# A change to a kernel

A Trainium2 kernel in raw Bass. Each change is traced through the code before it is run; then its result is given, and at the end why.

## The inputs

From the reference program:

~~~python
kernel_name = 'mk_recurrent_d1_jaxref_r4_7fabcd'
_drawn_inputs = setup_inputs
def setup_inputs(seed: int=0):
    np.random.seed(seed)
    _w = jnp.asarray
    def _L0_attn_setup():
        import jax, jax.numpy as jnp
        import numpy as np
        B, S, D = (4, 512, 256)
        SCALE = 1.0 / np.sqrt(D)
        key = jax.random.key(seed)
        k1, k2, k3 = jax.random.split(key, 3)
        x = jax.random.normal(k1, (B, S, D), dtype=jnp.float32)
        bound = 1.0 / np.sqrt(D)
        W_qk = jax.random.uniform(k2, (D, D), minval=-bound, maxval=bound, dtype=jnp.float32)
        W_v = jax.random.uniform(k3, (D, D), minval=-bound, maxval=bound, dtype=jnp.float32)
        alibi_slope = jnp.full((1,), 0.5, dtype=jnp.float32)
        return {'x': x, 'W_qk': W_qk, 'W_v': W_v, 'alibi_slope': alibi_slope}
    _L0_attn_in = _L0_attn_setup()
    def _L0_ffn_setup():
        import math
        import jax, jax.numpy as jnp
        import numpy as np
        B, S, D, F, E = (8, 512, 256, 1024, 8)
        CAPACITY_FACTOR = 1.0
        key = jax.random.key(seed)
        k1, k2, k3, k4 = jax.random.split(key, 4)
        x = jax.random.normal(k1, (B, S, D), dtype=jnp.float32)
        Wr = jax.random.normal(k2, (D, E), dtype=jnp.float32) * (1.0 / math.sqrt(D))
        W1 = jax.random.normal(k3, (E, D, F), dtype=jnp.float32) * (1.0 / math.sqrt(D))
        W2 = jax.random.normal(k4, (E, F, D), dtype=jnp.float32) * (1.0 / math.sqrt(F))
        return {'x': x, 'Wr': Wr, 'W1': W1, 'W2': W2}
    _L0_ffn_in = _L0_ffn_setup()
    _d = {'L0_attn_x': _L0_attn_in['x'], 'L0_attn_W_qk': _L0_attn_in['W_qk'], 'L0_attn_W_v': _L0_attn_in['W_v'], 'L0_attn_alibi_slope': _L0_attn_in['alibi_slope'], 'L0_ffn_Wr': _L0_ffn_in['Wr'], 'L0_ffn_W1': _L0_ffn_in['W1'], 'L0_ffn_W2': _L0_ffn_in['W2']}
    _x0 = _d['L0_attn_x']
    _d['L0_attn_x'] = jax.random.normal(jax.random.fold_in(jax.random.key(seed), 1), (2, 2048, 256), dtype=_x0.dtype)
    del _x0
    return _d
def setup_inputs(seed=0):
    import zlib
    import numpy as np
    out = dict(_drawn_inputs(seed))
    spreads = {}
    factors = {'L0_attn_W_qk': 3.262}
    for name, (base, spread) in spreads.items():
        noise = np.random.default_rng([zlib.crc32(name.encode()), seed]).standard_normal(out[name].shape)
        drawn = base * np.exp(spread * noise) if base else spread * noise
        out[name] = jnp.asarray(drawn.astype(out[name].dtype))
    for name, factor in factors.items():
        out[name] = (out[name] * factor).astype(out[name].dtype)
    return out
~~~

## The kernel

This version passes the check below. Parts that the changes do not touch are left out, as marked.

~~~python
from contextlib import ExitStack
import concourse.bass as bass
from concourse import mybir
P = 128
B, S, D = 2, 2048, 256
E, F = 8, 1024
T = B * S
CAP = T // E
KD = D // P
NT = S // P
TILES = B * NT
GT = 4
GTOK = GT * P
NG = NT // GT
GROUPS = B * NG
NF = F // P
SJ = CAP // P
ROW = D + 8
PCOL, TCOL = 0, 1
NOWHERE = float(1 << 20)
PIECE = 512
WCOLS = KD * F
PIECES = WCOLS // PIECE
X_UP = 2.0 ** 2
ACC_DOWN = 2.0 ** -8 / X_UP
W_TOP = 14
E_TOP = 4
UNDO = 2.0 ** 8
SM_SCALE = 2.0 ** -4
P_UP = 2.0 ** 14
VCOLS = D + 2
EPS = 1e-5
HALVED = 6
SPLIT, QRY, VAL = -1, 0, KD
RANK = HALVED
UNITS = HALVED + 1
LATE = GROUPS - 1
REST = TILES - GT
HB = 4
NX = 3
LEAD = 2
SPLIT_AT = {1: (0, 1), 2: (2,), 3: (3,), 4: (4,), 5: (5,), 6: (6, 7)}
MAX_AT = {2: (0, 1), 3: (2, 3), 4: (4, 5), 5: (6, 7)}
# ... lines 44 to 47 left out
ALU = mybir.AluOpType
ACT = mybir.ActivationFunctionType
AX = mybir.AxisListType
def chunks(t):
    return t % NT // GT + 1 if 0 <= t < TILES else 0
def chunk_no(t, c):
    return sum(chunks(k) for k in range(t)) + c
def chunk_blocks(t, c):
    return GT if c < chunks(t) - 1 else t % GT + 1
def key_slot(b, g):
    return g if g else b * NG
def coming(t):
    return chunks(t + 1) if t + 1 != REST else 0
def left(t):
    return chunks(t - 1) if t != REST else 0
def unit_no(g, n):
    order = n if g < LATE else n - VAL if n >= VAL else GT + 1 + n - QRY
    return g * UNITS + order
def half_no(g, n):
    order = n if g < LATE else n - VAL if n >= VAL else GT + n - QRY
    return g * HALVED + order
def layer_kernel(nc, x, w_qk, w_v, slope, w_r, w_e, out, slots, rows, tops, gates):
    with ExitStack() as ctx:
        def sb(name, shape, dt=F32):
            return ctx.enter_context(nc.sbuf_tensor(name, shape, dt))
        def sem(name):
            return ctx.enter_context(nc.semaphore(name))
        ident = sb("ident", [P, P])
        before = sb("before", [P, P], F16)
# ... lines 77 to 79 left out
        bias = sb("bias", [P, S])
        slope_c = sb("slope_c", [P, 1])
# ... lines 82 to 92 left out
        bias_mul = sb("bias_mul", [P, 1])
# ... lines 94 to 96 left out
        xg = [sb(f"xg{k}", [P, GT, D]) for k in range(2)]
        so = [sb(f"so{k}", [P, GT, D]) for k in range(2)]
        xn = sb("xn", [P, GT, D])
# ... lines 100 to 105 left out
        note = [xnr[k][:, :, D:ROW] for k in range(NX)]
        stats = sb("stats", [P, GT, 6])
        mv = [sb(f"mv{k}", [P, GT, 2]) for k in range(2)]
# ... lines 109 to 114 left out
        rstd = [sb(f"rstd{k}", [P, GT]) for k in range(2)]
# ... lines 116 to 123 left out
        below = sb("below", [P, GT, E])
        lexp = sb("lexp", [P, GT, E])
        lsum = sb("lsum", [P, GT])
# ... lines 127 to 175 left out
        bank = [ctx.enter_context(nc.psum_tensor(f"bank{k}", [P, 512], F32)) for k in range(8)]
# ... lines 177 to 205 left out
        bias_made = sem("bias_made")
        masked = sem("masked")
        small_scaled = sem("small_scaled")
        small_hi = sem("small_hi")
        values_ready = sem("values_ready")
        ready = sem("ready")
        bias_raw = sem("bias_raw")
        pool_step = sem("pool_step")
        dve_step = sem("dve_step")
        var_made = sem("var_made")
        rstd_made = sem("rstd_made")
        xn_made = sem("xn_made")
        x_turned = sem("x_turned")
        xT_front = sem("xT_front")
        xT_rear = sem("xT_rear")
        xn_hi = sem("xn_hi")
        xn_lo = sem("xn_lo")
        aux_full = sem("aux_full")
        aux_read = sem("aux_read")
        hi_made = sem("hi_made")
        below_made = sem("below_made")
        lexp_made = sem("lexp_made")
        chosen_made = sem("chosen_made")
        prob_set = sem("prob_set")
# ... lines 230 to 271 left out
        def score_bank(t, n):
            return aux[n % 2] if t == REST else sc_ps[n % 2]
        def least(t):
            return cmin[:, t % 2, 0:1] if chunks(t) == 1 else rmin[:, t % 2:t % 2 + 1]
        def steps(t):
            return range(max(coming(t), chunks(t), left(t)))
        def last_step(t, c):
            return c == len(steps(t)) - 1
        def units_after(t, c):
            g, j = t // GT + 1, t % GT
            first, last = c == 0, last_step(t, c)
            late = [(0, RANK)] * (t == 0 and first)
            if g >= LATE:
                mine = []
            elif j == 0:
                mine = [QRY, QRY + 1] * last
            else:
                mine = [[VAL, VAL + 1], [VAL + 2, VAL + 3], [RANK]][j - 1] * first
            at, when = (1, last) if t // GT == NG else (GT - 2, last)
            later = [(g + 1, SPLIT)] * (j == at and when and g + 1 < LATE)
            end = {REST - 7: [SPLIT] * last,
                   REST - 5: [VAL, VAL + 1] * last,
                   REST - 4: [VAL + 2, VAL + 3] * first + [RANK] * last,
                   REST - 2: [QRY, QRY + 1] * last}.get(t, [])
            return late + [(g, n) for n in mine] + later + [(LATE, n) for n in end]
        FIRST_MAX, FIRST_SCALE, FIRST_SPLIT = (8, 9, 10, 11), 12, tuple(range(12, 20))
        SECOND_MAX = (22, 23, 24, 25, 25, 26, 26, 27)
        SECOND_LOAD = 20
        FIRST_ROWS = REST - 2
        def share(tiles, t):
            n = 2 * PIECES // len(tiles)
            at = [k for k in range(len(tiles)) if tiles[k] == t]
            return range(at[0] * n, (at[-1] + 1) * n) if at else ()
        def piece(q):
            return q // PIECES, slice(q % PIECES * PIECE, (q % PIECES + 1) * PIECE)
        def parts(g):
            return [slice(j, j + 1) for j in range(GT)] if g == 0 else [slice(0, GT)]
        def parts_to(g, j):
            return j + 1 if g == 0 else GT + g
        def turned_to(g):
            return ((g - 2) // NX + 1) * GT * 16
        def apart(eng):
            eng.sem_inc(passed, 1)
        @block.sync
        def _(sp):
# ... lines 317 to 321 left out
            def spread(e):
                sp.wait_ge(w_maxed, e + 1)
                sp.dma_start(tops[e, 0:2 * P].rearrange("(p m) -> p m", m=2), wmax[:, :]).then_inc(w_put, 16)
                sp.wait_ge(w_put, e * 16 + 16)
                sp.dma_start(wall[:, :], tops[e, 0:2 * P].partition_broadcast(P)).then_inc(w_spread, 16)
            def turn(g):
                at = key_slot(g // NG, g % NG)
                if g > NG:
                    sp.wait_ge(score_full, chunk_no(NT, 0))
                for j in range(GT):
                    sp.wait_ge(xn_lo, parts_to(g, j))
                    sp.dma_start_transpose(xT[:, at, j, :, :], halves[g % NX][:, j, :]).then_inc(xT_in[g % NX], 16)
            def group_out(g):
                k, n = g % 2, (g // 2 + 1) * 16
                sp.wait_ge(x_in[k], n)
                sp.dma_start(out_g[g], xg[k][:, :, :]).then_inc(out_first[k], 16)
                sp.dma_start(rows_g[g][:, :, 0:D], xg[k][:, :, :]).then_inc(rows_x[k], 16)
            def group_in(g):
                k, n = g % 2, (g // 2 + 1) * 16
                sp.wait_ge(xn_made, parts_to(g, GT - 1))
                sp.wait_ge(out_first[k], n)
                sp.wait_ge(rows_x[k], n)
                sp.dma_start(xg[k][:, :, :], x_g[g + 2]).then_inc(x_in[k], 16)
            def group_s(g):
                sp.wait_ge(s_made, g * GT + GT)
                sp.dma_start(rows_g[g][:, :, D:2 * D], so[g % 2][:, :, :]).then_inc(rows_s[g % 2], 16)
            def next_rows(e):
                k = e % 2
                if e >= 2:
                    sp.wait_ge(h_full, (e - 1) * NF)
                    sp.wait_ge(idx_made, e - 1)
                sp.dma_start(enote[k][:, :, :], slots_e[e][:, :, D:ROW]).then_inc(enote_in[k], 16)
                sp.dma_start_transpose(xeT[k][:, :, :], slots_r[e]).then_inc(xeT_in[k], 16)
            def next_weights(e):
                k = e % 2
                sp.wait_ge(w_lo, (e - 1) * 2 * PIECES)
                sp.dma_start(wraw[k][:, :, :], w_k[e]).then_inc(w_in[k], 16)
# ... lines 359 to 389 left out
            def gates_out(e):
                sp.wait_ge(gate_made, (e + 1) * SJ + 2 * SJ)
                sp.dma_start(gates_e[e], gate[:, :, :]).then_inc(gates_put, 16)
# ... lines 393 to 409 left out
        def _(pool):
            g_ = nc.gpsimd
            count = [0]
            def step(ins):
                count[0] += 1
                ins.then_inc(pool_step, 1)
            def settle():
                pool.wait_ge(pool_step, count[0])
# ... lines 418 to 441 left out
            def inverse(g):
                k = g % 2
                pool.wait_ge(var_made, g + 1)
                if g:
                    pool.wait_ge(rstd_made, g)
                step(g_.tensor_tensor(rec[:, :], var[k][:, :], power[:, :], ALU.pow))
                settle()
                step(g_.tensor_tensor(sq[:, :], rec[:, :], rec[:, :], ALU.mult))
                settle()
                step(g_.tensor_tensor(sqv[:, :], sq[:, :], var[k][:, :], ALU.mult))
                settle()
                step(g_.tensor_scalar(newton[:, :], sqv[:, :], -0.5, 1.5, ALU.mult, ALU.add))
                settle()
                g_.tensor_tensor(rstd[k][:, :], newton[:, :], rec[:, :], ALU.mult).then_inc(rstd_made, 1)
            def normed(g):
                pool.wait_ge(rstd_made, g + 1)
                pool.wait_ge(xn_lo, parts_to(g - 1, GT - 1))
                for j in range(GT):
                    last = g_.tensor_scalar(xn[:, j, :], xg[g % 2][:, j, :], mv[g % 2][:, j, 0:1],
                                            rstd[g % 2][:, j:j + 1], ALU.subtract, ALU.mult)
                last.then_inc(xn_made, 1)
            def route(g):
# ... lines 464 to 480 left out
                settle()
                step(g_.tensor_tensor(kept[:, :], far[:, :], keep[:, :], ALU.mult))
                settle()
                g_.tensor_scalar(slot_idx[g % NX][:, :], kept[:, :], NOWHERE, None, ALU.add).then_inc(slot_made, 1)
            inverse(0)
            inverse(1)
            pool.wait_ge(bias_made, 1)
            g_.affine_select(out=bias[:, S - P:S], in_=bias[:, S - P:S], compare_op=ALU.is_ge, fill=-3e38,
                             base=0, pattern=[[-1, P]], channel_multiplier=1).then_inc(masked, 1)
            pool.sem_inc(gate_made, 2 * SJ)
            pool.sem_inc(done_made, SJ)
            pool.sem_inc(put_over, 1)
            for g in range(GROUPS):
                k = g % NX
                if g == 0:
                    inverse(2)
                elif 3 <= g + 1 < GROUPS:
                    inverse(g + 1)
                    normed(g + 1)
                pool.wait_ge(xn_lo, parts_to(g, GT - 1))
                if g >= NX:
                    pool.wait_ge(slots_out[k], g // NX * GT * 16)
# ... lines 503 to 505 left out
                route(g)
                pool.wait_ge(prob_set, g + 1)
                pool.wait_ge(slot_made, g + 1)
                if g == 0:
# ... lines 510 to 514 left out
            def fetch(e, k, j):
                g_.indirect_dma_start(
                    back[k][j][:, :], None, rows[:, :],
                    bass.IndirectOffsetOnAxis(ap=get_idx[k][:, j:j + 1], axis=0)).then_inc(back_in[j], 16)
# ... lines 519 to 527 left out
            def put(e, k, j):
                pool.wait_ge(done_made, e * SJ + j + 1 + SJ)
                apart(pool)
                g_.indirect_dma_start(
                    out[:, :], bass.IndirectOffsetOnAxis(ap=put_idx[k][:, j:j + 1], axis=0),
                    back[k][j][:, 0:D], None, bounds_check=REST * P - 1, oob_is_err=False
                    ).then_inc(out_put[j], 16)
            def put_landed(e):
                for j in range(SJ):
                    pool.wait_ge(out_put[j], e * 16 + 16)
                pool.sem_inc(put_over, 1)
# ... lines 539 to 567 left out
            for j in range(2):
                pool.wait_ge(s_made, REST + j + 1)
                g_.tensor_tensor(last_s[:, j, :], last_s[:, j, :], last_g[:, j, :], ALU.mult).then_inc(last_product, 1)
                pool.wait_ge(last_product, j + 1)
                g_.tensor_tensor(last_s[:, j, :], last_s[:, j, :], last_in[:, j, :], ALU.add).then_inc(mixed_pool, 1)
            for j in range(SJ):
                pool.wait_ge(out_put[j], 16 * E)
        @block.vector
        def _(dve):
            v = nc.vector
            count = [0]
            def step(ins):
                count[0] += 1
                ins.then_inc(dve_step, 1)
                dve.wait_ge(dve_step, count[0])
            def norm_stats(g, tiles):
                k = g % 2
                dve.wait_ge(x_in[k], (g // 2 + 1) * 16)
                for j in tiles:
                    last = v.bn_stats(stats[:, j, :], xg[k][:, j, :])
                step(last)
            def norm_var(g):
                if g >= 2:
                    dve.wait_ge(xn_made, parts_to(g - 2, GT - 1))
                for j in range(GT):
                    last = v.bn_aggr(mv[g % 2][:, j, :], stats[:, j, :])
                step(last)
                v.tensor_scalar(var[g % 2][:, :], mv[g % 2][:, :, 1], EPS, None, ALU.add).then_inc(var_made, 1)
            def normed(g, j):
                dve.wait_ge(rstd_made, g + 1)
                if g:
                    dve.wait_ge(xn_hi, parts_to(g - 1, GT - 1))
                k = g % 2
                last = v.tensor_scalar(xn[:, j, :], xg[k][:, j, :], mv[k][:, j, 0:1], rstd[k][:, j:j + 1],
                                       ALU.subtract, ALU.mult)
                if g == 0 or j == GT - 1:
                    last.then_inc(xn_made, 1)
            def split(g):
                k = g % NX
                if g >= NX:
                    dve.wait_ge(slots_out[k], g // NX * GT * 16)
                    if g - NX < 2:
                        dve.wait_ge(x_turned, (g - NX) * 2 + 2)
                    else:
                        dve.wait_ge(xT_in[k], turned_to(g - NX))
                for j in parts(g):
                    dve.wait_ge(xn_hi, parts_to(g, j.start))
                    v.scalar_tensor_tensor(xn_l[k][:, j, :], xn[:, j, :], X_UP, xn_h[k][:, j, :],
                                           ALU.mult, ALU.subtract).then_inc(xn_lo, 1)
            def rear(g):
                dve.wait_ge(x_turned, 2 * g + 2)
                v.tensor_copy(xT[:, g, 2:4, :, :].rearrange("p j k t -> p (j k t)"), x_ps[1][:, :]
                              ).then_inc(xT_rear, 1)
# ... lines 621 to 627 left out
            def scales(top, exp, up, dn, bits=W_TOP):
                step(v.tensor_scalar(exp, top, 2.0 ** -100, None, ALU.max))
                step(v.tensor_scalar(exp.bitcast(I32), exp.bitcast(I32), 0x7F800000, None, ALU.bitwise_and))
                step(v.tensor_scalar(up.bitcast(I32), exp.bitcast(I32), float((2 * 127 + bits) << 23), -1.0,
                                     ALU.subtract, ALU.mult))
                step(v.tensor_scalar(dn.bitcast(I32), exp.bitcast(I32), float(bits << 23), None, ALU.subtract))
# ... lines 634 to 644 left out
            def query_weights():
                dve.wait_ge(small_hi, 1)
                v.scalar_tensor_tensor(wqk_l[:, :, :], wsmall[:, 0], small_up[:, 0:1], wqk_h[:, :, :],
                                       ALU.mult, ALU.subtract).then_inc(ready, 1)
            def value_weights():
                dve.wait_ge(small_hi, 2)
                v.scalar_tensor_tensor(wvr_l[:, :, D:D + E], wsmall[:, 2, :, 0:E], small_up[:, 2:3],
                                       wvr_h[:, :, D:D + E], ALU.mult, ALU.subtract)
                for k in range(KD):
                    dve.wait_ge(small_hi, 3 + k)
                    last = v.scalar_tensor_tensor(wvr_l[:, k, 0:D], tr_ps[k][:, 0:D], small_up[:, 1:2],
                                                  wvr_h[:, k, 0:D], ALU.mult, ALU.subtract)
                last.then_inc(values_ready, 1)
            def bias_table():
                dve.wait_ge(bias_raw, 1)
                dve.wait_ge(slope_in, 16)
                v.tensor_scalar(bias[:, :], bias[:, :], slope_c[:, 0:1], bias_mul[:, 0:1], ALU.mult, ALU.mult
                                ).then_inc(bias_made, 1)
            def unit(g, n):
                if n == SPLIT:
                    split(g)
                    return
                u = unit_no(g, n)
                a, at = aux[u % 2], key_slot(g // NG, g % NG)
                if n < HALVED:
                    dve.wait_ge(hi_made, half_no(g, n) + 1)
                if n < VAL:
                    v.scalar_tensor_tensor(qT_l[g % 2][:, n - QRY, :], a[:, :], ACC_DOWN, qT_h[g % 2][:, n - QRY, :],
                                           ALU.mult, ALU.subtract).then_inc(aux_read, 1)
                elif n < RANK:
                    j = n - VAL
                    v.scalar_tensor_tensor(v_l[:, at, j, :], a[:, 0:D], ACC_DOWN, v_h[:, at, j, 0:D],
                                           ALU.mult, ALU.subtract)
                    v.tensor_scalar(logits[:, j, :], a[:, D:D + E], logit_mul[:, 0:1], None, ALU.mult
                                    ).then_inc(aux_read, 1)
                    if j == GT - 1:
                        choose(g, u)
                else:
                    dve.wait_ge(aux_full, u + 1)
                    v.tensor_copy(counts[:, :, :], a[:, 0:(GT + 1) * E].rearrange("p (j e) -> p j e", e=E)
                                  ).then_inc(aux_read, 1)
            def choose(g, u):
                dve.wait_ge(aux_read, u + 1)
                if g:
                    dve.wait_ge(slot_made, g)
                step(v.tensor_reduce(lmax[:, :], logits[:, :, :], AX.X, ALU.max))
                v.tensor_tensor(below[:, :, :], logits[:, :, :], lmax[:, :].unsqueeze(2).to_broadcast([P, GT, E]),
                                ALU.subtract).then_inc(below_made, 1)
                dve.wait_ge(below_made, g + 1)
                step(v.scalar_tensor_tensor(key[:, :, :], below[:, :, :], 0.0, ranks[:, :, :],
                                            ALU.is_equal, ALU.mult))
                step(v.tensor_reduce(kmax[:, :], key[:, :, :], AX.X, ALU.max))
                v.tensor_tensor(chosen[:, :, :], key[:, :, :], kmax[:, :].unsqueeze(2).to_broadcast([P, GT, E]),
                                ALU.is_equal).then_inc(chosen_made, 1)
                v.tensor_scalar(limit[:, :], kmax[:, :], -float(CAP), float((E + 1) * CAP), ALU.mult, ALU.add)
                dve.wait_ge(lexp_made, g + 1)
                step(v.tensor_reduce(lsum[:, :], lexp[:, :, :], AX.X, ALU.add))
                v.reciprocal(note[g % NX][:, :, PCOL], lsum[:, :]).then_inc(prob_set, 1)
            def score(t, c):
                n, w, k = chunk_no(t, c), chunk_blocks(t, c) * P, t % 2
                lo = S - P - t % NT * P + c * GTOK
                dve.wait_ge(score_full, n + 1)
                last = v.tensor_tensor_reduce(sc[:, k, c * GTOK:c * GTOK + w], score_bank(t, n)[:, 0:w],
                                              bias[:, lo:lo + w], score_mul[:, 0:1], 3e38, ALU.add, ALU.min,
                                              cmin[:, k, c:c + 1])
                last.then_inc(score_read, 1)
                if c == chunks(t) - 1:
                    dve.wait_ge(score_read, n + 1)
                    if c:
                        v.tensor_reduce(rmin[:, k:k + 1], cmin[:, k, 0:c + 1], AX.X, ALU.min
                                        ).then_inc(least_made, 1)
                    else:
                        dve.sem_inc(least_made, 1)
            def low(t, c):
                n, w = chunk_no(t, c), chunk_blocks(t, c) * P
                cols = slice(c * GTOK, c * GTOK + w)
                dve.wait_ge(pT_hi, n + 1)
                v.scalar_tensor_tensor(pT_l[:, t % 2, cols], tr_ps[n % 2][:, 0:w], P_UP, pT_h[:, t % 2, cols],
                                       ALU.mult, ALU.subtract).then_inc(pT_lo, 1)
            def finish(t):
                k, g = t % 2, t // GT
# ... lines 726 to 739 left out
            def largest(buf, q):
                m, cols = piece(q)
                last = v.tensor_reduce(pmax[:, m, q % PIECES:q % PIECES + 1], buf[:, m, cols], AX.X, ALU.max,
                                       apply_absolute_value=True)
                if q == 2 * PIECES - 1:
                    step(last)
                    v.tensor_reduce(wmax[:, :], pmax[:, :, :], AX.X, ALU.max).then_inc(w_maxed, 1)
            def repeat_top(e):
                dve.wait_ge(w_turned, e - 1)
                step(v.tensor_reduce(wrow[:, :], w_turn, AX.X, ALU.max))
                v.tensor_copy(wrep[:, :], wrow[:, 0:1].to_broadcast([2, P])).then_inc(w_repeated, 1)
            def scale(e, k):
                if e < 2:
                    dve.wait_ge(w_spread, e * 16 + 16)
                    step(v.tensor_reduce(wtop[:, :], wall[:, :].rearrange("p (q m) -> p m q", m=2), AX.X, ALU.max))
                    scales(wtop[:, :], wexp[:, :], wup[k][:, :], wdn[:, :], E_TOP)
                else:
                    dve.wait_ge(w_told, e - 1)
                    scales(w_back, wexp[:, :], wup[k][:, :], wdn[:, :], E_TOP)
                v.tensor_scalar(ymul[k][:, :], wdn[:, 0:1], wdn[:, 1:2], 1.0 / X_UP, ALU.mult, ALU.mult
                                ).then_inc(w_scaled, 1)
            def split_low(buf, e, k, q):
                m, cols = piece(q)
                dve.wait_ge(w_hi, e * 2 * PIECES + q + 1)
                v.scalar_tensor_tensor(w_l[k][:, m, cols], buf[:, m, cols], wup[k][:, m:m + 1], w_h[k][:, m, cols],
                                       ALU.mult, ALU.subtract).then_inc(w_lo, 1)
            def take_rows(e):
                k = e % 2
                dve.wait_ge(enote_in[k], e // 2 * 16 + 16)
                dve.wait_ge(w_scaled, e + 1)
                if e:
                    dve.wait_ge(put_over, e)
                v.tensor_scalar(pk[k][:, :], enote[k][:, :, PCOL], ymul[k][:, 0:1], None, ALU.mult)
                v.tensor_scalar(get_idx[k][:, :], enote[k][:, :, TCOL], float(REST * P - 1), None, ALU.min)
                v.tensor_copy(put_idx[k][:, :], enote[k][:, :, TCOL]).then_inc(idx_made, 1)
            def hidden(m, f):
                dve.wait_ge(h_hi, m + 1)
                v.scalar_tensor_tensor(hid_l[:, f % HB, :], sc_ps[f % 2][:, :], 0.0, hid_h[:, f % HB, :],
                                       ALU.max, ALU.subtract).then_inc(h_lo, 1)
            split(0)
            query_weights()
            rear(0)
            norm_var(1)
            v.tensor_scalar(score_mul[:, :], small_dn[:, 0:1], -SM_SCALE * UNDO / X_UP, None, ALU.mult)
            v.tensor_scalar(value_mul[:, :], small_dn[:, 1:2], UNDO, None, ALU.mult)
            step(v.tensor_scalar(logit_mul[:, :], small_dn[:, 2:3], 1.0 / X_UP, None, ALU.mult))
            value_weights()
            for n in range(RANK):
                unit(0, n)
                if n == VAL - 1:
                    bias_table()
                if n == VAL:
                    dve.wait_ge(masked, 1)
                    score(0, 0)
                    for j in range(GT):
                        normed(1, j)
                if n == VAL + 1:
                    split(1)
            rear(1)
            def tile(t):
                for c in steps(t):
                    if c < coming(t):
                        score(t + 1, c)
                    if c < chunks(t):
                        low(t, c)
                    if c == left(t) - 1:
                        finish(t - 1)
                    for g, n in units_after(t, c):
                        unit(g, n)
# ... lines 809 to 866 left out
        def _(act):
            a_ = nc.scalar
            act.dma_start(xg[0][:, :, :], x_g[0]).then_inc(x_in[0], 16)
            act.dma_start(xg[1][:, :, :], x_g[1]).then_inc(x_in[1], 16)
            act.wait_ge(consts_made, 1)
            act.wait_ge(small_in, 48)
            act.dma_start(slots.rearrange("(k p) r -> p k r", p=P),
                          empty[:, :].unsqueeze(1).to_broadcast([P, T // P, ROW])).then_inc(slots_empty, 16)
            def split(g):
                k = g % NX
                if g >= NX:
                    act.wait_ge(slots_out[k], g // NX * GT * 16)
                    if g - NX < 2:
                        act.wait_ge(x_turned, (g - NX) * 2 + 2)
                    else:
                        act.wait_ge(xT_in[k], turned_to(g - NX))
                for j in parts(g):
                    act.wait_ge(xn_made, parts_to(g, j.start))
                    a_.activation(xn_h[k][:, j, :], xn[:, j, :], ACT.Copy, scale=X_UP).then_inc(xn_hi, 1)
            def unit(g, n):
                if n == RANK:
                    return
                if n == SPLIT:
                    split(g)
                    return
                u = unit_no(g, n)
                a, at = aux[u % 2], key_slot(g // NG, g % NG)
                act.wait_ge(aux_full, u + 1)
                if n < VAL:
                    a_.activation(qT_h[g % 2][:, n - QRY, :], a[:, :], ACT.Copy, scale=ACC_DOWN).then_inc(hi_made, 1)
                else:
                    a_.activation(v_h[:, at, n - VAL, 0:D], a[:, 0:D], ACT.Copy, scale=ACC_DOWN).then_inc(hi_made, 1)
                    if n == RANK - 1:
                        act.wait_ge(below_made, g + 1)
                        a_.activation(lexp[:, :, :], below[:, :, :], ACT.Exp).then_inc(lexp_made, 1)
            def probs(t, cs):
                k = t % 2
                act.wait_ge(least_made, t + 1)
                for c in cs:
                    cols = slice(c * GTOK, c * GTOK + chunk_blocks(t, c) * P)
                    a_.activation(sc[:, k, cols], sc[:, k, cols], ACT.Exp, bias=least(t), scale=-1.0
                                  ).then_inc(exp_made, 1)
            def high(t, c):
                n, w = chunk_no(t, c), chunk_blocks(t, c) * P
                act.wait_ge(turned, n + 1)
                a_.activation(pT_h[:, t % 2, c * GTOK:c * GTOK + w], tr_ps[n % 2][:, 0:w], ACT.Copy, scale=P_UP
                              ).then_inc(pT_hi, 1)
            def split_high(buf, e, k, q):
                m, cols = piece(q)
                act.wait_ge(w_scaled, e + 1)
                a_.activation(w_h[k][:, m, cols], buf[:, m, cols], ACT.Copy, scale=wup[k][:, m:m + 1]
                              ).then_inc(w_hi, 1)
            def hidden(m, f):
                act.wait_ge(h_full, m + 1)
                a_.activation(hid_h[:, f % HB, :], sc_ps[f % 2][:, :], ACT.Relu).then_inc(h_hi, 1)
            def small_highs():
                act.wait_ge(small_scaled, 1)
                a_.activation(wqk_h[:, :, :], wsmall[:, 0], ACT.Copy, scale=small_up[:, 0:1]).then_inc(small_hi, 1)
                front(0)
                a_.activation(wvr_h[:, :, D:D + E], wsmall[:, 2, :, 0:E], ACT.Copy, scale=small_up[:, 2:3]
                              ).then_inc(small_hi, 1)
                for k in range(KD):
                    act.wait_ge(wv_turned, k + 1)
                    a_.activation(wvr_h[:, k, 0:D], tr_ps[k][:, 0:D], ACT.Copy, scale=small_up[:, 1:2]
                                  ).then_inc(small_hi, 1)
            def front(g):
                act.wait_ge(x_turned, 2 * g + 1)
                a_.activation(xT[:, g, 0:2, :, :].rearrange("p j k t -> p (j k t)"), x_ps[0][:, :], ACT.Copy
                              ).then_inc(xT_front, 1)
            split(0)
            small_highs()
            for n in range(RANK):
                unit(0, n)
                if n == VAL:
                    probs(0, range(1))
                if n == VAL + 1:
                    split(1)
            front(1)
            def tile(t):
                for c in steps(t):
                    if c < chunks(t):
                        high(t, c)
                    if (t, c) == (REST, 1):
                        a_.activation(warm[:, 3:4], empty[:, 0:1], ACT.Exp)
                    ahead = min(coming(t), 2) if last_step(t, c) and (c or t % GT != 1) else 0
                    if ahead:
                        probs(t + 1, range(ahead))
                    for g, n in units_after(t, c):
                        unit(g, n)
                if ahead < coming(t):
                    probs(t + 1, range(ahead, coming(t)))
            for t in range(REST):
                tile(t)
                for q in share(FIRST_SPLIT, t):
                    split_high(raw, 0, 0, q)
            act.wait_ge(consts_made, 1)
            a_.activation(warm[:, 0:1], empty[:, 0:1], ACT.Silu)
            for f in range(LEAD):
                hidden(f, f)
            def expert(e):
                k, o, more = e % 2, 1 - e % 2, e + 1 < E
                for f in range(NF):
# ... lines 969 to 976 left out
                    if more:
                        for q in SPLIT_AT.get(f, ()):
                            split_high(wraw[o], e + 1, o, q)
                act.wait_ge(idx_made, e + 1)
                if e:
                    act.wait_ge(gates_put, e * 16)
                for j in range(SJ):
                    act.wait_ge(y_full, e * (SJ // 2) + j // 2 + 1)
                    act.wait_ge(done_made, e * SJ + SJ)
                    a_.activation(gate[:, j, :], y_ps[k][j], ACT.Silu, scale=pk[k][:, j:j + 1]).then_inc(gate_made, 1)
            for e in range(E):
                expert(e)
# ... lines 989 to 991 left out
        def _(pe):
            def product(ps, a_h, a_l, b_h, b_l, first, last, shared=False):
                pe.matmul(ps, a_h, b_h, start=first, stop=False, skip_group_check=shared)
                pe.matmul(ps, a_h, b_l, start=False, stop=False, skip_group_check=shared)
                return pe.matmul(ps, a_l, b_h, start=False, stop=last, skip_group_check=shared)
            def unit(g, n):
                u = unit_no(g, n)
                a, at = aux[u % 2], key_slot(g // NG, g % NG)
                if n == SPLIT:
                    return
                if u >= 2:
                    pe.wait_ge(aux_read, u - 1)
                if u == g * UNITS:
                    if g < 2:
                        pe.wait_ge(xT_front, g + 1)
                        pe.wait_ge(xT_rear, g + 1)
                    else:
                        pe.wait_ge(xT_in[g % NX], turned_to(g))
                    if g == 0:
                        pe.wait_ge(ready, 1)
                if n < VAL:
                    cols = slice((n - QRY) * P, (n - QRY + 1) * P)
                    for d in range(KD):
                        last = product(a[:, :], wqk_h[:, d, cols], wqk_l[:, d, cols],
                                       xT[:, at, :, d, :], xT[:, at, :, KD + d, :], d == 0, d == KD - 1)
                elif n < RANK:
                    if u == VAL:
                        pe.wait_ge(values_ready, 1)
                    j = n - VAL
                    for d in range(KD):
                        last = product(a[:, 0:D + E], xT[:, at, j, d, :], xT[:, at, j, KD + d, :],
                                       wvr_h[:, d, :], wvr_l[:, d, :], d == 0, d == KD - 1)
                else:
                    pe.wait_ge(chosen_made, g + 1)
                    pe.matmul(a[:, 0:GT * E], before[:, :], chosen[:, :, :], start=True, stop=False,
                              skip_group_check=True)
                    for j in range(GT - 1):
                        pe.matmul(a[:, (j + 1) * E:GT * E], ones[:, :],
                                  chosen[:, j:j + 1, :].to_broadcast([P, GT - 1 - j, E]),
                                  start=False, stop=False, skip_group_check=True)
                    for j in range(GT):
                        last = pe.matmul(a[:, GT * E:GT * E + E], ones[:, :], chosen[:, j, :], start=False,
                                         stop=j == GT - 1, skip_group_check=True)
                last.then_inc(aux_full, 1)
            def score(t, c):
                n, m, w, g = chunk_no(t, c), chunk_blocks(t, c), chunk_blocks(t, c) * P, t // GT
                at = key_slot(t // NT, c)
                if c == 0 and t % GT == 0:
                    pe.wait_ge(aux_read, unit_no(g, VAL - 1) + 1)
                if n >= 2:
                    pe.wait_ge(score_read, n - 1)
                rows_ = slice(t % GT * P, (t % GT + 1) * P)
                for d in range(KD):
                    last = product(score_bank(t, n)[:, 0:w], qT_h[g % 2][:, d, rows_], qT_l[g % 2][:, d, rows_],
                                   xT[:, at, 0:m, d, :], xT[:, at, 0:m, KD + d, :], d == 0, d == KD - 1)
                last.then_inc(score_full, 1)
            def turn(t, c):
                n = chunk_no(t, c)
                pe.wait_ge(exp_made, n + 1)
                if n >= 2:
                    pe.wait_ge(pT_lo, n - 1)
                for q in range(chunk_blocks(t, c)):
                    col = c * GTOK + q * P
                    last = pe.transpose(tr_ps[n % 2][:, q * P:(q + 1) * P], sc[:, t % 2, col:col + P], ident[:, :])
                last.then_inc(turned, 1)
# ... lines 1057 to 1073 left out
            def up(e, f, k, first=False):
                if f == 0:
                    pe.wait_ge(w_lo, e * 2 * PIECES + PIECES)
                    pe.wait_ge(xeT_in[k], e // 2 * 16 + 16)
                if not first:
                    pe.wait_ge(h_lo, e * NF + f - 1)
                for d in range(KD):
                    cols = slice(d * F + f * P, d * F + (f + 1) * P)
                    last = product(sc_ps[f % 2][:, :], w_h[k][:, 0, cols], w_l[k][:, 0, cols],
                                   xeT[k][:, d, :], xeT[k][:, KD + d, :], d == 0, d == KD - 1)
                last.then_inc(h_full, 1)
            def down(e, f, k, tiles=range(SJ)):
                if f == 0:
                    pe.wait_ge(w_lo, (e + 1) * 2 * PIECES)
                    pe.wait_ge(gate_made, (e + 1) * SJ)
                pe.wait_ge(h_lo, e * NF + f + 1)
                cols = slice(f * D, (f + 1) * D)
                for j in tiles:
                    rows_ = slice(j * P, (j + 1) * P)
                    last = product(y_ps[k][j], hid_h[:, f % HB, rows_], hid_l[:, f % HB, rows_],
                                   w_h[k][:, 1, cols], w_l[k][:, 1, cols], f == 0 and j % 2 == 0, f == NF - 1, True)
                    if f == NF - 1 and j % 2:
                        last.then_inc(y_full, 1)
            def warm_up(n):
                for _ in range(n):
                    pe.matmul(sc_ps[0][:, :], ones[:, :], before[:, :].unsqueeze(1).to_broadcast([P, 4, P]),
                              start=True, stop=True)
            def turn_x(g):
                for h in range(2):
                    if g:
                        pe.wait_ge(xT_rear if h else xT_front, 1)
                    for j in range(2 * h, 2 * h + 2):
                        pe.wait_ge(xn_lo, parts_to(g, j))
                        for b in range(2 * KD):
                            at = (j % 2 * 2 * KD + b) * P
                            last = pe.transpose(x_ps[h][:, at:at + P], halves[g][:, j, b * P:(b + 1) * P],
                                                ident_h[:, :])
                    last.then_inc(x_turned, 1)
# ... lines 1112 to 1121 left out
            pe.wait_ge(small_repeated, 1)
            pe.transpose(small_back, small_rep[:, :], ident[0:3, 0:3]).then_inc(small_spread, 1)
            warm_up(6)
            turn_x(0)
            for n in range(RANK):
                unit(0, n)
                if n == QRY + 1:
                    score(0, 0)
            turn_x(1)
            def tile(t):
                for c in steps(t):
                    if c < coming(t):
                        score(t + 1, c)
                    if c < left(t):
                        values(t - 1, c)
                    if c < chunks(t):
                        turn(t, c)
                    for g, n in units_after(t, c):
                        unit(g, n)
# ... lines 1141 to 1184 left out
def kernel(**inputs):
# ... lines 1186 to 1188 left out
    def plain(name):
        return np.ascontiguousarray(np.asarray(inputs[name]))
# ... lines 1191 to 1198 left out
    args = [nc.dram_tensor(n, a.shape, mybir.dt.from_np(a.dtype), kind="ExternalInput").ap()
            for n, a in arrays.items()]
    args.append(nc.dram_tensor("out_0", (T, D), F32, kind="ExternalOutput").ap())
    args.append(nc.dram_tensor("slots", (T, ROW), F32).ap())
    args.append(nc.dram_tensor("rows", (REST * P, 2 * D), F32).ap())
    args.append(nc.dram_tensor("tops", (E + 1, 3 * P), F32).ap())
    args.append(nc.dram_tensor("gates", (T, D), F32).ap())
# ... lines 1206 to 1209 left out
~~~

## The check

Each version is built for the chip and then run in the instruction-level simulator with its race detector on. The run must end, and the outputs must be finite and agree with the reference within bounds. A version can fail by a data race, a semaphore race, a deadlock, NaN or inf, wrong values, a read of memory that it has not written, or a refusal by the build. The simulator fills memory that was never written with NaN and refuses most reads of bytes that still belong to an earlier tile. The race detector takes semaphore waits and drains, with what follows from them, as order. Queue order serves between TensorE's matmuls and transposes, except in the row-tile case below; on another engine it does not order a compute instruction's write after an earlier compute instruction's read, whatever the distance. It also counts as data races, when nothing orders them, two engines on one PSUM bank and 32-partition quadrant, reads included; two matmuls from different row tiles of one tiling mode into one bank and quadrant; and two Pool instructions in which different Q7 cores both read or both write the same 16 partitions, the cores being counted from each operand's start partition. A wait on an engine's compute instruction covers its earlier compute instructions. Most reads of SBUF or PSUM bytes last written under another tensor's name are refused, padding included.

## Change 1, to the kernel above

~~~diff
--- before.py
+++ after.py
@@ -31,7 +31,7 @@
 VCOLS = D + 2
 EPS = 1e-5
 HALVED = 6
-SPLIT, QRY, VAL = -1, 0, KD
+PICK, SPLIT, QRY, VAL = -2, -1, 0, KD
 RANK = HALVED
 UNITS = HALVED + 1
 LATE = GROUPS - 1
@@ -60,12 +60,6 @@
     return chunks(t + 1) if t + 1 != REST else 0
 def left(t):
     return chunks(t - 1) if t != REST else 0
-def unit_no(g, n):
-    order = n if g < LATE else n - VAL if n >= VAL else GT + 1 + n - QRY
-    return g * UNITS + order
-def half_no(g, n):
-    order = n if g < LATE else n - VAL if n >= VAL else GT + n - QRY
-    return g * HALVED + order
 def layer_kernel(nc, x, w_qk, w_v, slope, w_r, w_e, out, slots, rows, tops, gates):
     with ExitStack() as ctx:
         def sb(name, shape, dt=F32):
@@ -210,6 +204,8 @@
         values_ready = sem("values_ready")
         ready = sem("ready")
         bias_raw = sem("bias_raw")
+        bias_rest = sem("bias_rest")
+        xn_half = sem("xn_half")
         pool_step = sem("pool_step")
         dve_step = sem("dve_step")
         var_made = sem("var_made")
@@ -280,20 +276,31 @@
         def units_after(t, c):
             g, j = t // GT + 1, t % GT
             first, last = c == 0, last_step(t, c)
-            late = [(0, RANK)] * (t == 0 and first)
+            late = [(0, PICK)] * (t == 0 and first) + [(0, RANK)] * (t == 1 and first)
             if g >= LATE:
                 mine = []
             elif j == 0:
                 mine = [QRY, QRY + 1] * last
+            elif j < GT - 1:
+                mine = [2 * j + VAL - 2, 2 * j + VAL - 1] * first + [PICK] * (j == GT - 2 and last and t % NT >= GT)
+            elif t % NT < GT:
+                mine = [PICK] * first + [RANK] * last
             else:
-                mine = [[VAL, VAL + 1], [VAL + 2, VAL + 3], [RANK]][j - 1] * first
+                mine = [RANK] * first
             at, when = (1, last) if t // GT == NG else (GT - 2, last)
             later = [(g + 1, SPLIT)] * (j == at and when and g + 1 < LATE)
             end = {REST - 7: [SPLIT] * last,
                    REST - 5: [VAL, VAL + 1] * last,
-                   REST - 4: [VAL + 2, VAL + 3] * first + [RANK] * last,
+                   REST - 4: [VAL + 2, VAL + 3, PICK] * first + [RANK] * last,
                    REST - 2: [QRY, QRY + 1] * last}.get(t, [])
             return late + [(g, n) for n in mine] + later + [(LATE, n) for n in end]
+        in_order = [(0, n) for n in range(RANK)]
+        in_order += [(g, n) for t in range(REST) for c in steps(t) for g, n in units_after(t, c) if n >= QRY]
+        in_halves = [(g, n) for g, n in in_order if n < RANK]
+        def unit_no(g, n):
+            return in_order.index((g, n))
+        def half_no(g, n):
+            return in_halves.index((g, n))
         FIRST_MAX, FIRST_SCALE, FIRST_SPLIT = (8, 9, 10, 11), 12, tuple(range(12, 20))
         SECOND_MAX = (22, 23, 24, 25, 25, 26, 26, 27)
         SECOND_LOAD = 20
@@ -339,6 +346,8 @@
             def group_in(g):
                 k, n = g % 2, (g // 2 + 1) * 16
                 sp.wait_ge(xn_made, parts_to(g, GT - 1))
+                if g == 1:
+                    sp.wait_ge(xn_half, 1)
                 sp.wait_ge(out_first[k], n)
                 sp.wait_ge(rows_x[k], n)
                 sp.dma_start(xg[k][:, :, :], x_g[g + 2]).then_inc(x_in[k], 16)
@@ -484,6 +493,12 @@
                 g_.tensor_scalar(slot_idx[g % NX][:, :], kept[:, :], NOWHERE, None, ALU.add).then_inc(slot_made, 1)
             inverse(0)
             inverse(1)
+            pool.wait_ge(xn_lo, parts_to(0, GT - 1))
+            pool.wait_ge(rstd_made, 2)
+            for j in range(GT // 2, GT):
+                last = g_.tensor_scalar(xn[:, j, :], xg[1][:, j, :], mv[1][:, j, 0:1], rstd[1][:, j:j + 1],
+                                        ALU.subtract, ALU.mult)
+            last.then_inc(xn_half, 1)
             pool.wait_ge(bias_made, 1)
             g_.affine_select(out=bias[:, S - P:S], in_=bias[:, S - P:S], compare_op=ALU.is_ge, fill=-3e38,
                              base=0, pattern=[[-1, P]], channel_multiplier=1).then_inc(masked, 1)
@@ -493,6 +508,8 @@
             for g in range(GROUPS):
                 k = g % NX
                 if g == 0:
+                    g_.tensor_scalar(bias[:, 0:S - GTOK], bias[:, 0:S - GTOK], slope_c[:, 0:1], bias_mul[:, 0:1],
+                                     ALU.mult, ALU.mult).then_inc(bias_rest, 1)
                     inverse(2)
                 elif 3 <= g + 1 < GROUPS:
                     inverse(g + 1)
@@ -589,6 +606,8 @@
             def norm_var(g):
                 if g >= 2:
                     dve.wait_ge(xn_made, parts_to(g - 2, GT - 1))
+                    if g == 3:
+                        dve.wait_ge(xn_half, 1)
                 for j in range(GT):
                     last = v.bn_aggr(mv[g % 2][:, j, :], stats[:, j, :])
                 step(last)
@@ -600,7 +619,7 @@
                 k = g % 2
                 last = v.tensor_scalar(xn[:, j, :], xg[k][:, j, :], mv[k][:, j, 0:1], rstd[k][:, j:j + 1],
                                        ALU.subtract, ALU.mult)
-                if g == 0 or j == GT - 1:
+                if g == 0 or j == (GT // 2 if g == 1 else GT) - 1:
                     last.then_inc(xn_made, 1)
             def split(g):
                 k = g % NX
@@ -658,11 +677,14 @@
             def bias_table():
                 dve.wait_ge(bias_raw, 1)
                 dve.wait_ge(slope_in, 16)
-                v.tensor_scalar(bias[:, :], bias[:, :], slope_c[:, 0:1], bias_mul[:, 0:1], ALU.mult, ALU.mult
-                                ).then_inc(bias_made, 1)
+                v.tensor_scalar(bias[:, S - GTOK:S], bias[:, S - GTOK:S], slope_c[:, 0:1], bias_mul[:, 0:1], ALU.mult,
+                                ALU.mult).then_inc(bias_made, 1)
             def unit(g, n):
                 if n == SPLIT:
                     split(g)
+                    return
+                if n == PICK:
+                    choose(g)
                     return
                 u = unit_no(g, n)
                 a, at = aux[u % 2], key_slot(g // NG, g % NG)
@@ -677,14 +699,15 @@
                                            ALU.mult, ALU.subtract)
                     v.tensor_scalar(logits[:, j, :], a[:, D:D + E], logit_mul[:, 0:1], None, ALU.mult
                                     ).then_inc(aux_read, 1)
-                    if j == GT - 1:
-                        choose(g, u)
                 else:
                     dve.wait_ge(aux_full, u + 1)
                     v.tensor_copy(counts[:, :, :], a[:, 0:(GT + 1) * E].rearrange("p (j e) -> p j e", e=E)
                                   ).then_inc(aux_read, 1)
-            def choose(g, u):
-                dve.wait_ge(aux_read, u + 1)
+                    dve.wait_ge(lexp_made, g + 1)
+                    step(v.tensor_reduce(lsum[:, :], lexp[:, :, :], AX.X, ALU.add))
+                    v.reciprocal(note[g % NX][:, :, PCOL], lsum[:, :]).then_inc(prob_set, 1)
+            def choose(g):
+                dve.wait_ge(aux_read, unit_no(g, RANK - 1) + 1)
                 if g:
                     dve.wait_ge(slot_made, g)
                 step(v.tensor_reduce(lmax[:, :], logits[:, :, :], AX.X, ALU.max))
@@ -697,13 +720,12 @@
                 v.tensor_tensor(chosen[:, :, :], key[:, :, :], kmax[:, :].unsqueeze(2).to_broadcast([P, GT, E]),
                                 ALU.is_equal).then_inc(chosen_made, 1)
                 v.tensor_scalar(limit[:, :], kmax[:, :], -float(CAP), float((E + 1) * CAP), ALU.mult, ALU.add)
-                dve.wait_ge(lexp_made, g + 1)
-                step(v.tensor_reduce(lsum[:, :], lexp[:, :, :], AX.X, ALU.add))
-                v.reciprocal(note[g % NX][:, :, PCOL], lsum[:, :]).then_inc(prob_set, 1)
             def score(t, c):
                 n, w, k = chunk_no(t, c), chunk_blocks(t, c) * P, t % 2
                 lo = S - P - t % NT * P + c * GTOK
                 dve.wait_ge(score_full, n + 1)
+                if (t, c) == (GT, 0):
+                    dve.wait_ge(bias_rest, 1)
                 last = v.tensor_tensor_reduce(sc[:, k, c * GTOK:c * GTOK + w], score_bank(t, n)[:, 0:w],
                                               bias[:, lo:lo + w], score_mul[:, 0:1], 3e38, ALU.add, ALU.min,
                                               cmin[:, k, c:c + 1])
@@ -780,20 +802,20 @@
             query_weights()
             rear(0)
             norm_var(1)
+            bias_table()
             v.tensor_scalar(score_mul[:, :], small_dn[:, 0:1], -SM_SCALE * UNDO / X_UP, None, ALU.mult)
             v.tensor_scalar(value_mul[:, :], small_dn[:, 1:2], UNDO, None, ALU.mult)
             step(v.tensor_scalar(logit_mul[:, :], small_dn[:, 2:3], 1.0 / X_UP, None, ALU.mult))
             value_weights()
             for n in range(RANK):
                 unit(0, n)
-                if n == VAL - 1:
-                    bias_table()
+                if n == QRY:
+                    for j in range(GT // 2):
+                        normed(1, j)
                 if n == VAL:
                     dve.wait_ge(masked, 1)
                     score(0, 0)
-                    for j in range(GT):
-                        normed(1, j)
-                if n == VAL + 1:
+                if n == VAL + 2:
                     split(1)
             rear(1)
             def tile(t):
@@ -880,11 +902,17 @@
                         act.wait_ge(x_turned, (g - NX) * 2 + 2)
                     else:
                         act.wait_ge(xT_in[k], turned_to(g - NX))
+                if g == 1:
+                    act.wait_ge(xn_half, 1)
                 for j in parts(g):
                     act.wait_ge(xn_made, parts_to(g, j.start))
                     a_.activation(xn_h[k][:, j, :], xn[:, j, :], ACT.Copy, scale=X_UP).then_inc(xn_hi, 1)
             def unit(g, n):
+                if n == PICK:
+                    return
                 if n == RANK:
+                    act.wait_ge(below_made, g + 1)
+                    a_.activation(lexp[:, :, :], below[:, :, :], ACT.Exp).then_inc(lexp_made, 1)
                     return
                 if n == SPLIT:
                     split(g)
@@ -896,9 +924,6 @@
                     a_.activation(qT_h[g % 2][:, n - QRY, :], a[:, :], ACT.Copy, scale=ACC_DOWN).then_inc(hi_made, 1)
                 else:
                     a_.activation(v_h[:, at, n - VAL, 0:D], a[:, 0:D], ACT.Copy, scale=ACC_DOWN).then_inc(hi_made, 1)
-                    if n == RANK - 1:
-                        act.wait_ge(below_made, g + 1)
-                        a_.activation(lexp[:, :, :], below[:, :, :], ACT.Exp).then_inc(lexp_made, 1)
             def probs(t, cs):
                 k = t % 2
                 act.wait_ge(least_made, t + 1)
@@ -937,9 +962,8 @@
             small_highs()
             for n in range(RANK):
                 unit(0, n)
-                if n == VAL:
+                if n == VAL + 1:
                     probs(0, range(1))
-                if n == VAL + 1:
                     split(1)
             front(1)
             def tile(t):
@@ -995,13 +1019,13 @@
                 pe.matmul(ps, a_h, b_l, start=False, stop=False, skip_group_check=shared)
                 return pe.matmul(ps, a_l, b_h, start=False, stop=last, skip_group_check=shared)
             def unit(g, n):
+                if n < QRY:
+                    return
                 u = unit_no(g, n)
                 a, at = aux[u % 2], key_slot(g // NG, g % NG)
-                if n == SPLIT:
-                    return
                 if u >= 2:
                     pe.wait_ge(aux_read, u - 1)
-                if u == g * UNITS:
+                if n == (VAL if g == LATE else QRY):
                     if g < 2:
                         pe.wait_ge(xT_front, g + 1)
                         pe.wait_ge(xT_rear, g + 1)
@@ -1125,7 +1149,7 @@
             turn_x(0)
             for n in range(RANK):
                 unit(0, n)
-                if n == QRY + 1:
+                if n == VAL:
                     score(0, 0)
             turn_x(1)
             def tile(t):
~~~

### Trace

1. Hunks in diff order.
- `PICK = -2` is added. `unit_no` and `half_no` leave module level.
- Semaphores `bias_rest` and `xn_half` are added.
- `units_after` places PICK apart from RANK. `in_order` and `in_halves` now give `unit_no` and `half_no`.
- SP `group_in(1)` waits `xn_half`.
- Pool normalises `xn[:, 2:4]` of group 1, and scales `bias[:, 0:1536]`.
- DVE: `norm_var(3)` waits `xn_half`; `normed(1, 1)` increments `xn_made`; `bias_table` covers columns 1536 to 2047 and runs earlier; `choose` becomes PICK; `lsum` and `prob_set` move to RANK; `score(GT, 0)` waits `bias_rest`; the prelude order changes.
- ACT: `split(1)` waits `xn_half`; `lexp` moves to RANK; `probs(0)` comes after VAL+1.
- PE: the `xT` wait is keyed on QRY (VAL for LATE); `score(0, 0)` follows VAL.

2. Constants: NT=16, GT=4, TILES=32, GROUPS=8, LATE=7, REST=28, VAL=2, RANK=6.
The order for t=0 (one step) is (0,PICK), (1,0), (1,1). For t=1 it is (0,RANK), (1,2), (1,3). For t=2 it is (1,4), (1,5), (2,SPLIT). t=3 has `steps` = 2, since `coming(3)` = chunks(4) = 2, so PICK(1) falls at c=0 and RANK(1) at c=1.
Indices: group 0 takes 0 to 5, (1,0)=6, (1,1)=7, (0,RANK)=8, (1,2)=9 to (1,5)=12, RANK(1)=13. From there numbering is seven per group again.

3. Middle and last trips. t=5 gives (2,2),(2,3); t=6 gives (2,4),(2,5) first, then PICK(2) and SPLIT(3) last; t=7 gives RANK(2).
In the second batch, t=18 has one step and no PICK. t=19 has `coming` = 2, so PICK(5) then RANK(5). t=22 ends with PICK(6), and t=23 starts with RANK(6) and ends with (7,2),(7,3). t=24 gives (7,4),(7,5),PICK first and RANK last. t=26 gives (7,0),(7,1), indices 54 and 55.
Each unit occurs once, so `in_order.index` finds all 56.

4. Do `aux` banks and semaphore values keep step?
PE waits `aux_read, u - 1`; ACT waits `aux_full, u + 1`; DVE waits `hi_made, half_no + 1`. All three walk the same list, and only RANK is absent from `in_halves`, matching ACT's lack of a `hi_made` increment there. RANK(0) uses `aux[0]` after `aux_read` 7. The bank's next writer, u=10, waits `aux_read` 9, the increment of the counts copy. For `aux[1]`, ACT's read at u=9 precedes DVE's through `hi_made`. Numbering and banks agree.

5. Are the `xT` waits of PE still in place? The first unit of group g<7 is QRY and of group 7 is VAL, exactly `n == (VAL if g == LATE else QRY)`. For `values_ready`, `u == VAL` still names (0,2). Covered.

6. Can the prelude lock up?
PE runs u0, u1, u2, score(0,0), u3, u4, u5. DVE runs u0, normed(1,0..1), u1, u2, score(0,0), u3, u4, split(1), u5. ACT runs u0 to u3, probs(0), split(1), u4, u5.
DVE's first `normed` needs `rstd_made` 2 and `xn_hi` 4; `norm_var(1)` has already given `var_made` 2 to Pool. Pool then needs `xn_lo` 4 (split(0), earlier on DVE) and `bias_made` 1 (now before u0), and gives `masked`.
PE's u3 needs `aux_read` 2. ACT's probs(0) needs `least_made` 1, which follows DVE u2 and PE's score. ACT split(1) needs `xn_made` 5 and `xn_half` 1, both independent of it. DVE u4 needs `hi_made` 5, which ACT gives after split(1) without waiting for DVE's split(1). No cycle.

7. `xn` for group 1: who may still be reading group 0?
Pool waits `xn_lo` 4, so DVE's lows are done, each of which had waited for its `xn_hi`. DVE waits `xn_hi` 4; its own split(0) reads need more than queue order, and the `step(last)` in `norm_var(1)` waits on a later DVE instruction. Pool writes j=2,3 and DVE j=0,1: disjoint.
Pool's inputs: `var_made` 2 covers `xg[1]` and `mv[1]`, and `pool.wait_ge(rstd_made, 2)` covers `rstd[1]`.

8. Readers and later writers of that half. `xn_made` stands at 4 after group 0 and 5 after `normed(1, 1)`, equal to `parts_to(1, 0)`. ACT also waits `xn_half`; DVE's split waits `xn_hi` 5, inheriting both. Group 2's writes wait `xn_hi` 5.
`xg[1]` is refilled only after `sp.wait_ge(xn_half, 1)`. `mv[1]` is rewritten after `norm_var(3)` waits `xn_half`, and `rstd[1]` after `var_made` 4, which follows that. The single `xn_half` increment is met by one cause.

9. Bias. Does a score read unscaled columns? `lo = 1920 - 128*(t%16) + 512c`. At t=3, lo=1536 and w=512, which stays inside the DVE part. At t=4, lo=1408, and the `(t, c) == (GT, 0)` wait on `bias_rest` stands in front of it; all later scores follow on DVE.
Pool's scaling needs raw bias, `slope_c` and `bias_mul`. Pool has waited `bias_made`, whose producer waited `bias_raw` and `slope_in` and read `bias_mul`. The mask covers 1920 to 2047 only, disjoint from 0 to 1535. The shared engine port costs time, not order, by the Trainium skill's SBUF page.
The write of `bias_mul` is unseen. None of the printed DVE lines between the new and old places of `bias_table` writes it, and `norm_var(1)` contains a settled step first.

10. Split of choose and RANK. `logits` of group 1 are written from t=1 on, after choose(0) at t=0 waited `below_made` 1. `below` is read by ACT at RANK(g); DVE waits `lexp_made, g + 1` there, before PICK(g+1). `lexp` is rewritten only after `below_made` g+2, behind the settled `lsum`. `counts`, `limit` and `chosen` are protected by `slot_made, g` in PICK, which always precedes RANK of the same group. The limit write precedes the counts copy on DVE.
`note` is written at RANK, after split(g) has waited `slots_out`; Pool's scatter follows `prob_set`.

11. Does the later `prob_set` starve Pool? PICK(1) at t=3 needs `slot_made` 1, from route(0), fed by RANK(0) at t=1 and preceded on Pool by the bias scaling and inverse(2). SPLIT(3) at t=6 needs normed(3) on Pool, behind `prob_set` 2 from t=3. SPLIT(6) at t=17 needs `prob_set` 5, from RANK(4) at t=15. SPLIT(7) at t=21 needs `prob_set` 6, from RANK(5) at t=19. PICK(7) at t=24 needs RANK(6) at t=23. Each supplier is earlier.

12. `route` and `values` are partly or wholly left out, so their `aux_read` targets cannot be checked, nor can the DVE placement of group 2's statistics. Nothing printed contradicts the new numbering.

13. Weighing: no fault follows from the printed lines. The riskiest new access is Pool's write of `xn[:, 2:4]` for group 1, closed in front by `pool.wait_ge(xn_lo, parts_to(0, GT - 1))` and behind by `act.wait_ge(xn_half, 1)`. The forecast is a pass, with residual risk in an unseen target for `aux_read`.

Verdict before the run: it passes the check (chance of passing: 86 in 100).

### Result

The version passed the check. It also gave the right result on a Trainium2 chip.

## Why change 1 passed

A near version failed with a data race:

~~~text
RaceCondition: Single-core race (core 0)
WRITE(xg1) without proper synchronization with prior op READ(xg1) which is Pool instruction #32, but this WRITE is only synchronized with Pool instructions through #31. The current op is SDMA packets on HWDGE queue of SP (qSPDynamicHW) engines 0,1,2,3,4,5,6,7,8,9,10,11,12,13,14,15 (#10 on engine 0).
[cut]
~~~

From that version to this one:

~~~diff
--- before.py
+++ after.py
@@ -347,4 +347,6 @@
                 k, n = g % 2, (g // 2 + 1) * 16
                 sp.wait_ge(xn_made, parts_to(g, GT - 1))
+                if g == 1:
+                    sp.wait_ge(xn_half, 1)
                 sp.wait_ge(out_first[k], n)
                 sp.wait_ge(rows_x[k], n)
@@ -605,4 +607,6 @@
                 if g >= 2:
                     dve.wait_ge(xn_made, parts_to(g - 2, GT - 1))
+                    if g == 3:
+                        dve.wait_ge(xn_half, 1)
                 for j in range(GT):
                     last = v.bn_aggr(mv[g % 2][:, j, :], stats[:, j, :])
~~~

The easiest place to break is the refill of `xg[1]`. Group 1's normalisation is now divided: DVE reads `xg[1]` for j=0,1 and increments `xn_made` to 5, while Pool reads it for j=2,3 and increments `xn_half`. `group_in(1)` waits `parts_to(1, GT - 1)` = 5, which the DVE half alone meets. Only `sp.wait_ge(xn_half, 1)` holds the DMA of `x_g[3]` behind Pool's reads.

The near version lacks that line. Its message names WRITE(xg1) by an SP-queue DMA against READ(xg1), Pool instruction #32, ordered only through #31. The pair is likely `group_in(1)` and one of the new Pool `tensor_scalar` reads. The ordering up to #31 likely comes through DVE's wait on `rstd_made`.

The second differing line, in `norm_var(3)`, waits for the same Pool reads before `mv[1]` is rewritten, though DVE's `split(1)` has already waited `xn_hi` 5, which ACT gives behind `xn_half`. The message does not name that pair.

Before the change, DVE made all of group 1's normalising reads, so `xn_made` 5 covered them. The deciding rule is the stated check: waits and what follows from them give order, and a wait on one engine's increment covers nothing on another unless that engine waited for it.

The other users also wait: ACT's `split(1)` on `xn_half`, and `score(GT, 0)` on `bias_rest`. The version also gave the right result on the chip.

The trace in hindsight. The forecast was right. Step 8 decided it: it set `sp.wait_ge(xn_half, 1)` before the refill of `xg[1]` and the same wait before `mv[1]` is rewritten, the two places where the near version differs. Recounted: `xn_made` 5, 56 units, `lo` 1536 at t=3 and 1408 at t=4, and `prob_set` 5 before SPLIT(6). Step 12 left open `values`, `route` and the placement of group 2's statistics; the pass closes these for the checker. Step 9's unseen write of `bias_mul` is settled likewise.

To carry over. When part of a loop moves to another engine, list every wait on the old completion semaphore that guards the inputs for reuse, as well as those that guard the output, and check that each also covers the new engine's reads.
